# A change to a kernel

A Trainium2 kernel in raw Bass. Each change is traced through the code before it is run; then its result is given, and at the end why.

## The inputs

The reference program's inputs, by name, type and shape:

~~~text
L0_attn_u: float32 [2, 2048, 128]
L0_attn_in_proj_w: float32 [642, 128]
L0_attn_conv_w: float32 [384, 1, 4]
L0_attn_conv_b: float32 [384]
L0_attn_dt_bias: float32 [2]
L0_attn_A_log: float32 [2]
L0_attn_D_param: float32 [2]
L0_attn_norm_w: float32 [256]
L0_attn_out_proj_w: float32 [128, 256]
L0_ffn_gate_w: float32 [8, 128]
L0_ffn_w1: float32 [8, 341, 128]
L0_ffn_w2: float32 [8, 341, 128]
L0_ffn_w3: float32 [8, 128, 341]
~~~

## The kernel

This version passes the check below. Parts that the changes do not touch are left out, as marked.

~~~python
from contextlib import ExitStack
import concourse.bass as bass
from concourse import mybir
F32 = mybir.dt.float32
U32 = mybir.dt.uint32
I32 = mybir.dt.int32
ALU = mybir.AluOpType
ACT = mybir.ActivationFunctionType
AX = mybir.AxisListType
P = 128
LN_EPS = 1e-5
RMS_EPS = 1e-5
DECAY_FLOOR = -104.0
TOP_K = 2
OOB = 65535
def rolled(eng, n, head, tail, unroll, body, done=0):
    first = -(-head // unroll)
    last = (n - tail) // unroll
    for s in range(done, first * unroll):
        body(s // unroll, s % unroll)
    with eng.Fori(first, last, 1) as g:
        for u in range(unroll):
            body(g, u)
    for s in range(last * unroll, n):
        body(s // unroll, s % unroll)
def fixed(i):
    return isinstance(i, int)
def from_(i, k):
    return not fixed(i) or i >= k
def before(i, n):
    return not fixed(i) or i < n
def build(nc, u, in_projT, conv_w, conv_b, dt_bias, A_log, D_param, norm_w, out_projT, gateT, w1T, w2T, w3T, out):
    BATCH, SEQ, D = u.shape
    N = BATCH * SEQ
    TILES = N // P
    Q = 4
    KC = Q // BATCH
    QUADS = TILES // Q
    E, HID = w1T.shape[1], w1T.shape[2]
    DI = norm_w.shape[0] * norm_w.shape[1]
    HEADS = dt_bias.shape[0]
    CONV = conv_b.shape[0] * conv_b.shape[1]
    TAPS = conv_w.shape[2]
    DS = (CONV - DI) // 2
    CT = CONV // P
    HALO = TAPS - 1
    W = Q * P
    SL_ = KC * P
    NL = E + HEADS
    HC = -(-HID // P)
    BLOCKS = (N * TOP_K) // P + E
    ROW = D + 2
    XD = 4
    LAG = 3
    R8 = 8
    assert D == P and HEADS == 2 and DI == HEADS * P and DS == 64 and BLOCKS % R8 == 0 and CT == 3
    with ExitStack() as ctx:
        def sb(name, shape, dt=F32):
            return ctx.enter_context(nc.sbuf_tensor(name, shape, dt))
        def sem(name):
            return ctx.enter_context(nc.semaphore(name))
        def sems(name, n):
            return [sem(f"{name}{k}") for k in range(n)]
        sorted_rows = nc.dram_tensor("sorted_rows", [BLOCKS * P, ROW], F32, kind="Internal").ap()
        slot_rows = nc.dram_tensor("slot_rows", [N * TOP_K, D], F32, kind="Internal").ap()
        ecum_rows = nc.dram_tensor("ecum_rows", [TILES * HEADS, P], F32, kind="Internal").ap()
        ident = sb("ident", [P, P])
        upper = sb("upper", [P, P])
        after = sb("after", [P, P])
# ... lines 70 to 76 left out
        block_no = sb("block_no", [1, BLOCKS])
# ... lines 78 to 87 left out
        EW = 2 * HID + HC * D
# ... lines 89 to 94 left out
        dt_all = sb("dt_all", [P, TILES, HEADS])
        a_all = sb("a_all", [P, TILES, HEADS])
        w_end = sb("w_end", [P, TILES, HEADS])
        e_tot = sb("e_tot", [P, TILES])
        expert_off = sb("expert_off", [1, 2 + BLOCKS], I32)
        state = [[sb(f"state{b}{k}", [P, P]) for k in range(2)] for b in range(BATCH)]
        WORK = 24 * 1024 + 512
        work = sb("work", [P, WORK])
# ... lines 103 to 124 left out
        xdt = [carve([Q, HEADS, P]) for _ in range(2)]
        ed = [carve([W]) for _ in range(HEADS)]
        cd = [carve([W]) for _ in range(2)]
        ebc = [carve([Q, P]) for _ in range(2)]
        aU = carve([HEADS, W])
        en = [carve([E]) for _ in range(6)]
        be = carve([BLOCKS, E])
        bn = carve([BLOCKS])
# ... lines 133 to 144 left out
        FILL = 8
        fill = carve([FILL, ROW])
        lg = carve([TILES, NL])
        V = [carve([TILES, E]) for _ in range(4)]
        VT = [carve([E, TILES]) for _ in range(5)]
# ... lines 150 to 156 left out
        bw = carve([Q, HEADS, DS])
# ... lines 158 to 174 left out
        bank = [ctx.enter_context(nc.psum_tensor(f"bank{k}", [P, 512], F32)) for k in range(8)]
# ... lines 176 to 197 left out
        r_off = sem("expert_offsets_ready")
# ... lines 199 to 205 left out
        r_ecum = sem("ecum_ready")
        r_tot = sem("chunk_decays_ready")
        r_ecT = sem("ecum_transposed")
        r_ecS = sem("ecum_copied")
        r_ecD = sem("ecum_stored")
        r_wo = sem("w_out_ready")
        sc_in = sem("rows_scattered")
        p_pre, p_z, p_T, p_G, p_D, p_st, p_y, p_O = (
            sem(n) for n in ("conv_in_projected", "z_projected", "x_transposed", "bc_product", "decay_sums",
                             "state_added", "y_ready", "out_projected"))
        s_pre, s_z, s_xs, s_ed, s_sq = (sem(n) for n in ("pre_copied", "z_silued", "conv_silued", "decays_exped",
                                                         "squares_ready"))
        v_halo, v_tap, v_conv, v_xdt, v_bw, v_gT, v_mT, v_S, v_ye, v_yg, v_ms, v_out = (
            sem(n) for n in ("halo_copied", "tap_added", "conv_ready", "xdt_ready", "bw_ready", "gT_ready",
                             "mT_ready", "state_ready", "y_skip_added", "y_gated", "mean_square_ready",
                             "mamba_added"))
        g_sq = sem("squares_summed")
        g_rms, g_ce, g_aU = sem("rms_ready"), sem("ce_ready"), sem("aU_ready")
        e_in = sems("ecum_in", 2)
        c_in = sems("c_copied", 2)
        m_in = sems("block_in", R8)
        m_pad = sem("pad_zeroed")
        m_T, m_h1, m_h2, m_ta, m_o = (sem(n) for n in ("rows_transposed", "h1_ready", "h2_ready",
                                                       "act_transposed", "expert_out_ready"))
        m_xg, m_s, m_a, m_aT, m_yo = (sem(n) for n in ("rowsT_ready", "silu_ready", "act_ready", "actT_ready",
                                                       "expert_rows_ready"))
        m_out = sems("expert_rows_out", R8)
        y_in = sems("slots_in", QUADS)
# ... lines 234 to 236 left out
        def tiles_view(dram):
            return dram.rearrange("b (i k p) d -> i p b k d", k=KC, p=P)
# ... lines 239 to 242 left out
        DECAY_HEADS = [(1, bank[7]), (0, bank[4])]
        def quad(t, i):
            return t[:, bass.ds(Q * i, Q)]
        def take_over_b(eng):
            eng.wait_ge(a_row, TOP_K * QUADS)
            eng.wait_ge(f_out, 16 * BLOCKS // FILL)
            eng.wait_ge(r_ecD, 16)
            eng.wait_ge(r_dest, 1)
        @block.sync
        def _(sp):
            def load_x(g, w):
                i = XD * g + w
                if from_(i, XD):
                    sp.wait_ge(a_stats, i - XD + 1)
                for b in range(BATCH):
                    sp.dma_start(acc[:, bass.ds(Q * i + KC * b, KC), :],
                                 u_v[i][:, b]).then_inc(x_in[w], 16)
                if fixed(i) and i == 1:
                    sp.dma_start(w_small[:, 0:E], gateT).then_inc(wts_route, 16)
                    sp.dma_start(w_small[:, E:NL], in_projT[:, 2 * DI + 2 * DS:]).then_inc(wts_route, 16)
            def small_weights():
                sp.dma_start(b_dt[:, :], dt_bias.partition_broadcast(P)).then_inc(wts, 16)
                sp.dma_start(a_log[:, :], A_log.partition_broadcast(P)).then_inc(wts, 16)
                sp.dma_start(d_skip[:, :], D_param.partition_broadcast(P)).then_inc(wts, 16)
                sp.dma_start(w_norm[:, :], norm_w).then_inc(wts, 16)
                sp.dma_start(b_conv[:, :], conv_b).then_inc(wts, 16)
                sp.dma_start(w_conv[:, :, :], conv_w).then_inc(wts, 16)
                sp.dma_start(w_out[:, :, :], out_projT.rearrange("(h p) d -> p h d", p=P)).then_inc(wts, 16)
                sp.dma_start(w_in[:, :], in_projT).then_inc(wts, 16)
# ... lines 272 to 287 left out
            def feed(g, w):
# ... lines 289 to 292 left out
                for h in range(HEADS):
                    sp.dma_start(ebc[w][DS * h:DS * h + DS],
                                 src[h].partition_broadcast(DS)).then_inc(e_in[w], 16)
                sp.wait_ge(s_xs, 3 * i + 3)
                if from_(i, 2):
                    sp.wait_ge(p_G, i - 1)
                for h in range(HEADS):
                    sp.dma_start(cd[w][DS * h:DS * h + DS, :], bcT[w][DS:2 * DS, :]).then_inc(c_in[w], 16)
            rolled(sp, QUADS, 2, 0, 2, feed)
            sp.wait_ge(sc_in, 16 * TOP_K * TILES)
            sp.wait_ge(v_conv, CT * QUADS)
            sp.wait_ge(s_xs, CT * QUADS)
            def load_block(g, w):
                if from_(g, 1):
                    sp.wait_ge(m_out[w], 16 * g)
                j = R8 * g + w
                sp.dma_start(xin[w], sorted_v[j]).then_inc(m_in[w], 16)
            rolled(sp, BLOCKS, R8, 0, R8, load_block)
            for w in range(R8):
                sp.wait_ge(m_out[w], 16 * (BLOCKS // R8))
            for i in range(QUADS):
                for b in range(BATCH):
# ... lines 315 to 317 left out
        def _(gp):
            def tri(t, pattern, cm, op):
                gp.affine_select(out=t[:, :], in_=t[:, :], compare_op=op, fill=0.0, base=0,
                                 pattern=[[pattern, P]], channel_multiplier=cm).then_inc(c_done, 1)
# ... lines 322 to 346 left out
            def ln(g, w):
                i = XD * g + w
                gp.wait_ge(a_mv, i + 1)
                if from_(i, XD):
                    gp.wait_ge(a_norm, i - XD + 1)
                gp.tensor_tensor(ve[w], mean_var[w][:, :, 1], eps_c[:, :], ALU.add).then_inc(a_ve, 1)
                gp.tensor_tensor(nmean[w], mean_var[w][:, :, 0], minus_c[:, :], ALU.mult).then_inc(a_ve, 1)
                gp.wait_ge(a_ve, 2 * i + 2)
                gp.tensor_tensor(rstd[w], ve[w], neg_half[:, :], ALU.pow).then_inc(a_rstd, 1)
                gp.wait_ge(a_rstd, i + 1)
                gp.tensor_tensor(nbias[w], nmean[w], rstd[w], ALU.mult).then_inc(a_nb, 1)
# ... lines 358 to 360 left out
            def link(ins):
                steps[0] += 1
                ins.then_inc(g_link, 1)
                gp.wait_ge(g_link, steps[0])
            def wide2(t):
                return t.unsqueeze(1).to_broadcast([P, TILES, HEADS])
# ... lines 367 to 389 left out
            def make_aU(i):
                for h, _ in DECAY_HEADS:
                    if i >= 1:
                        gp.wait_ge(p_D, HEADS * i)
                    gp.tensor_tensor(aU[:, h, :].rearrange("p (m t) -> p m t", m=Q),
                                     upper[:, :].unsqueeze(1).to_broadcast([P, Q, P]),
                                     quad(a_all, i)[:, :, h].unsqueeze(2).to_broadcast([P, Q, P]),
                                     ALU.mult).then_inc(g_aU, 1)
            def make_ce(q):
                v = q % 2
                gp.wait_ge(c_in[v], 16 * HEADS * (q // 2 + 1))
                gp.wait_ge(e_in[v], 16 * HEADS * (q // 2 + 1))
                if q >= 1:
                    gp.wait_ge(p_y, KC * q)
                gp.tensor_tensor(ce, cd[v], ebc[v].rearrange("p m t -> p (m t)"), ALU.mult).then_inc(g_ce, 1)
            all_rows = [(s, r) for r in range(TILES) for s in range(TOP_K)]
            def scatter(n):
                for s, r in all_rows[:n]:
                    gp.indirect_dma_start(
                        out=sorted_rows, out_offset=bass.IndirectOffsetOnAxis(ap=dest[:, s, r:r + 1], axis=0),
                        in_=rows[:, s, r, :], in_offset=None).then_inc(sc_in, 16)
                del all_rows[:n]
            gp.wait_ge(r_a, 1)
            make_aU(0)
            make_aU(1)
            for i in range(1, QUADS + 2):
                if i == 1:
                    take_over_b(gp)
                if i >= 2:
                    gp.wait_ge(s_sq, HEADS * (i - 1))
                    if i >= 3:
                        gp.wait_ge(p_O, i - 2)
                    gp.tensor_tensor(sq_sum, sq[:, 0, :], sq[:, 1, :], ALU.add).then_inc(g_sq, 1)
                if 2 <= i < QUADS:
                    make_aU(i)
# ... lines 425 to 427 left out
                if i >= 2:
                    gp.wait_ge(v_ms, i - 1)
                    if i >= 4:
                        gp.wait_ge(v_out, i - 3)
                    gp.tensor_tensor(rms[i % 2], ms[i % 2], neg_half[:, :], ALU.pow).then_inc(g_rms, 1)
                if i > 1:
# ... lines 434 to 436 left out
            def put(g, w):
                gp.wait_ge(m_yo, R8 * g + w + 1)
                gp.wait_ge(m_in[w], 16 * (g + 1))
                gp.indirect_dma_start(
                    out=slot_rows, out_offset=bass.IndirectOffsetOnAxis(ap=xin[w][:, D + 1:D + 2].bitcast(U32), axis=0),
                    in_=yo[w], in_offset=None, bounds_check=bound, oob_is_err=False).then_inc(m_out[w], 16)
            for j in range(BLOCKS):
                put(j // R8, j % R8)
        @block.scalar
        def _(act):
            def norm(g, w):
                i = XD * g + w
                if from_(i, 2):
                    act.wait_ge(a_tr, i - 1)
                    act.activation(xnT[:, bass.ds(W * (i - 2), W)], bank[(w - 2) % XD][:, :],
                                   ACT.Copy).then_inc(a_cpT, 1)
                if before(i, QUADS):
                    act.wait_ge(a_nb, i + 1)
# ... lines 455 to 460 left out
            rolled(act, QUADS + 2, XD, 2, XD, norm)
            def evac_pre(g, w, cs):
                i = 2 * g + w
                for c in cs:
                    act.wait_ge(p_pre, CT * i + c + 1)
                    if from_(i, 1):
                        act.wait_ge(v_halo, i)
                        act.wait_ge(s_xs, CT * (i - 1) + c + 1)
                    act.activation(pre[w][:, c, :, HALO:],
                                   bank[c % 2][:, :].rearrange("p (b t) -> p b t", b=BATCH), ACT.Copy)
                    act.activation(conv[:, c, :], bank[c % 2][:, :], ACT.Copy,
                                   scale=w_conv[:, c, TAPS - 1:TAPS]).then_inc(s_pre, 1)
            def silu_z(g, w):
                i = 2 * g + w
                for h in range(HEADS):
                    act.wait_ge(p_z, HEADS * i + h + 1)
                    if from_(i, 2):
                        act.wait_ge(v_yg, HEADS * (i - 1))
                    act.activation(zs[w][:, h, :], bank[1 - h][:, :], ACT.Silu).then_inc(s_z, 1)
            def silu_conv(g, w):
                i = 2 * g + w
                for c in range(CT):
                    act.wait_ge(v_conv, CT * i + c + 1)
                    if from_(i, 2):
                        act.wait_ge(p_T, CT * (i - 1))
                        act.wait_ge(p_G, i - 1)
                        act.wait_ge(v_yg, HEADS * (i - 1))
                        act.wait_ge(g_ce, i - 1)
                    act.activation(xT[w][:, c, :] if c < HEADS else bcT[w], conv[:, c, :], ACT.Silu,
                                   bias=b_conv[:, c:c + 1]).then_inc(s_xs, 1)
# ... lines 491 to 493 left out
            f_.then_inc(r_wo, 1)
            act.activation(neg_a[:, :], a_log[:, :], ACT.Exp).then_inc(r_na, 1)
            act.wait_ge(r_abs, 1)
            act.activation(sp_[4], sp_[3], ACT.Exp, scale=-1.0).then_inc(r_exp, 1)
            evac_pre(0, 0, range(CT))
            act.wait_ge(r_d, 1)
            act.activation(ex_top, tn[2], ACT.Exp).then_inc(r_ex, 1)
            act.wait_ge(r_cum, 1)
            C2 = TILES * HEADS
            act.activation(ecum.rearrange("p r h -> p (r h)"), bank[3][:, 0:C2], ACT.Exp).then_inc(r_ecum, 1)
            act.activation(w_end[:, :, :].rearrange("p r h -> p (r h)"), bank[3][:, C2:2 * C2], ACT.Exp)
            for h in range(HEADS):
                t = act.activation(e_tot[DS * h:DS * h + DS, :],
                                   bank[3][DS * h:DS * h + DS, 2 * C2 + h:3 * C2:HEADS], ACT.Exp)
            t.then_inc(r_tot, 1)
            act.wait_ge(r_ecT, 1)
            act.activation(ecT[0:C2, :], bank[2][0:C2, 0:P], ACT.Copy).then_inc(r_ecS, 1)
            act.wait_ge(a_row, TOP_K * QUADS)
            act.wait_ge(a_lg, QUADS)
            silu_z(0, 0)
            silu_conv(0, 0)
            def scan(g, w):
                i = 2 * g + w
                q, r = i - 1, i - 2
                if from_(i, 1) and before(i, QUADS + 1):
                    for n, (h, src) in enumerate(DECAY_HEADS):
                        act.wait_ge(p_D, HEADS * q + n + 1)
                        if from_(i, 2):
                            act.wait_ge(v_mT, HEADS * (q - 1) + n + 1)
                        act.activation(ed[h], src[:, :], ACT.Exp).then_inc(s_ed, 1)
                if from_(i, 2):
                    if fixed(i) and i == 2:
                        take_over_b(act)
                    for h in range(HEADS):
                        act.wait_ge(v_yg, HEADS * r + h + 1)
                        if from_(i, 3):
                            act.wait_ge(g_sq, r)
                        act.activation(sq[:, h, :], yg[:, h, :], ACT.Square).then_inc(s_sq, 1)
                if before(i, QUADS):
                    evac_pre(g, w, range(CT))
                    silu_z(g, w)
                    silu_conv(g, w)
            rolled(act, QUADS + 1, 4, 1, 2, scan, done=1)
            def evac_rows(i, w):
                v = w % 2
                act.wait_ge(m_T, i + 1)
                if from_(i, 2):
                    act.wait_ge(m_h2, i - 1)
                act.activation(xg[v], bank[2 + v][:, 0:P], ACT.Copy).then_inc(m_xg, 1)
            for w in range(2):
                evac_rows(w, w)
            scan(QUADS // 2, 1)
            def moe(g, w):
                j = R8 * g + w
                v = w % 2
                if before(j, BLOCKS):
                    act.wait_ge(m_h1, j + 1)
                    if from_(j, 2):
                        act.wait_ge(m_a, j - 1)
                    act.activation(s1[v][:, 0:HID], bank[v][:, 0:HID], ACT.Silu).then_inc(m_s, 1)
                if from_(j, 1) and before(j + 1, BLOCKS):
                    evac_rows(j + 1, w + 1)
                if from_(j, 2):
                    o = (w - 2) % R8
                    act.wait_ge(m_o, j - 1)
                    if from_(j, R8 + 2):
                        act.wait_ge(m_out[o], 16 * (g if w >= 2 else g - 1))
                    act.activation(yo[o], bank[4][:, 0:D], ACT.Copy).then_inc(m_yo, 1)
            rolled(act, BLOCKS + 2, R8 + 2, 3, R8, moe)
            for i in range(QUADS):
                act.wait_ge(f_res, i + 1)
                for b in range(BATCH):
                    act.dma_start(out_v[i][:, b], res[i][:, KC * b:KC * b + KC, :]).then_inc(o_out, 16)
            act.wait_ge(o_out, 16 * BATCH * QUADS)
        @block.vector
        def _(ve_):
            link_n = [0]
            def link(ins):
                link_n[0] += 1
                ins.then_inc(v_link, 1)
                ve_.wait_ge(v_link, link_n[0])
            ve_.memset(fill.rearrange("p q r -> p (q r)"), 0.0).then_inc(f_set, 1)
            ve_.wait_ge(f_set, 1)
            ve_.memset(fill[:, :, D + 1].bitcast(U32), OOB).then_inc(f_meta, 1)
            ve_.memset(w_exp_v[(HID % P) // 32 * 32:, :, EW - D:], 0.0).then_inc(w3_zero, 1)
            for b in range(BATCH):
                s = ve_.memset(state[b][0][:, :], 0.0)
            s.then_inc(s_zero, 1)
            def ln(g, w):
# ... lines 583 to 589 left out
                def copy_rows(s):
                    ve_.tensor_copy(quad(rows[:, s], i - LAG)[:, :, 0:D], xn[o]).then_inc(a_row, 1)
                if from_(i, LAG):
                    ve_.wait_ge(a_norm, i - LAG + 1)
# ... lines 594 to 611 left out
            def wide(t, n, width):
                return t.unsqueeze(2).to_broadcast([P, n, width])
            def mid(t, n, width):
                return t.unsqueeze(1).to_broadcast([P, n, width])
            def halo(g, w):
                i, v = 2 * g + w, 1 - w
                ve_.wait_ge(s_pre, CT * i)
                ve_.tensor_copy(pre[w][:, :, :, 0:HALO].rearrange("p s b t -> p (s b) t"),
                                pre[v][:, :, :, SL_:SL_ + HALO].rearrange("p s b t -> p (s b) t")
                                ).then_inc(v_halo, 1)
            def conv_taps(g, w, c):
                i = 2 * g + w
                if c == 0:
                    ve_.wait_ge(v_halo, i + 1)
                o = conv[:, c, :].rearrange("p (b t) -> p b t", b=BATCH)
                for k in range(HALO):
                    if k == 0:
                        ve_.wait_ge(s_pre, CT * i + c + 1)
                    else:
                        ve_.wait_ge(v_tap, (HALO - 1) * (CT * i + c) + k)
                    ve_.scalar_tensor_tensor(out=o, in0=pre[w][:, c, :, k:k + SL_], scalar=w_conv[:, c, k:k + 1],
                                             in1=o, op0=ALU.mult, op1=ALU.add
                                             ).then_inc(v_tap if k < HALO - 1 else v_conv, 1)
            for w in range(2):
                h0 = ve_.memset(pre[w][:, :, :, 0:HALO].rearrange("p s b t -> p (s b) t"), 0.0)
            h0.then_inc(v_halo, 1)
            ve_.wait_ge(c_done, 11 + TOP_K * BATCH)
            ve_.wait_ge(a_lg, QUADS)
# ... lines 640 to 653 left out
            ve_.tensor_tensor(VT[0], hot[0].rearrange("p r e -> p e r"), hot[1].rearrange("p r e -> p e r"),
                              ALU.add).then_inc(r_mask, 1)
            ve_.wait_ge(r_den, 1)
            ve_.reciprocal(sp_[6], sp_[5]).then_inc(r_inv, 1)
# ... lines 658 to 689 left out
            def state_step(q, k):
                if k == 0:
                    ve_.wait_ge(p_st, q + 1)
                    if from_(q, 1):
                        ve_.wait_ge(p_y, KC * q)
                        ve_.wait_ge(v_S, KC * q)
                    else:
                        ve_.wait_ge(s_zero, 1)
                else:
                    ve_.wait_ge(p_y, KC * q + 1)
                    ve_.wait_ge(v_S, KC * q + 1)
                for b in range(BATCH):
                    m = KC * b + k
                    s = ve_.scalar_tensor_tensor(
                        out=state[b][1 - k][:, :], in0=state[b][k][:, :],
                        scalar=e_tot[:, bass.ds(Q * q + m, 1)], in1=bank[7][:, P * m:P * m + P],
                        op0=ALU.mult, op1=ALU.add)
                s.then_inc(v_S, 1)
            def gate(r, w):
                for h in range(HEADS):
                    ve_.wait_ge(p_y, KC * (r + 1))
                    if from_(r, 1):
                        ve_.wait_ge(p_O, r)
                        ve_.wait_ge(s_sq, HEADS * r)
                    ve_.scalar_tensor_tensor(out=yg[:, h, :], in0=xT[w][:, h, :], scalar=d_skip[:, h:h + 1],
                                             in1=bank[5 + h][:, :], op0=ALU.mult, op1=ALU.add).then_inc(v_ye, 1)
                for h in range(HEADS):
                    ve_.wait_ge(v_ye, HEADS * r + h + 1)
                    ve_.wait_ge(s_z, HEADS * r + h + 1)
                    ve_.tensor_tensor(yg[:, h, :], yg[:, h, :], zs[w][:, h, :], ALU.mult).then_inc(v_yg, 1)
            def mean_square(r, w, sums):
                ve_.wait_ge(p_O, r + 1)
                if from_(r, 2):
                    ve_.wait_ge(g_rms, r - 1)
                ve_.tensor_scalar(ms[w], sums[:, 0:Q], 1.0 / DI, RMS_EPS, ALU.mult, ALU.add).then_inc(v_ms, 1)
            def add_mamba(r, w):
                ve_.wait_ge(g_rms, r + 1)
                for m in range(Q):
                    a = acc[:, Q * r + m, :]
                    o = ve_.scalar_tensor_tensor(out=a, in0=bank[4][:, P * m:P * m + P],
                                                 scalar=rms[w][:, m:m + 1], in1=a, op0=ALU.mult, op1=ALU.add)
                o.then_inc(v_out, 1)
            def scan(g, w):
                i = 2 * g + w
                q, r, v = i - 1, i - 2, 1 - w
                has_q = from_(i, 1) and before(i, QUADS + 1)
                has_r = from_(i, 2)
                has_i = before(i, QUADS)
                if has_r:
                    gate(r, w)
                if has_q:
                    for h in range(HEADS):
                        ve_.wait_ge(p_T, CT * q + h + 1)
                        if from_(i, 3):
                            ve_.wait_ge(p_y, KC * (q - 1))
                        ve_.tensor_tensor(xdt[v][:, :, h, :], bank[2 + h][:, :].rearrange("p (m t) -> p m t", m=Q),
                                          quad(dt_all, q)[:, :, h].unsqueeze(2).to_broadcast([P, Q, P]),
                                          ALU.mult).then_inc(v_xdt, 1)
                    ve_.wait_ge(p_T, CT * q + 3)
                    if from_(i, 2):
                        ve_.wait_ge(p_st, q)
                    else:
                        take_over_b(ve_)
                    for h in range(HEADS):
                        b_ = ve_.tensor_tensor(bw[:, :, h, :], bank[2][:, :].rearrange("p (m n) -> p m n", m=Q)[:, :, 0:DS],
                                               quad(w_end, q)[:, :, h].unsqueeze(2).to_broadcast([P, Q, DS]), ALU.mult)
                    b_.then_inc(v_bw, 1)
                if has_i:
                    halo(g, w)
                    conv_taps(g, w, 0)
                if has_q:
                    ve_.wait_ge(p_G, q + 1)
                    ve_.tensor_tensor(gT.rearrange("p (m t) -> p m t", m=Q),
                                      bank[3][:, :].rearrange("p (m t) -> p m t", m=Q),
                                      mid(upper[:, :], Q, P), ALU.mult).then_inc(v_gT, 1)
                if has_i:
                    conv_taps(g, w, 1)
                if has_q:
                    ve_.wait_ge(v_gT, q + 1)
                    for n, (h, _) in enumerate(DECAY_HEADS):
                        ve_.wait_ge(s_ed, HEADS * q + n + 1)
                        if from_(i, 2):
                            ve_.wait_ge(p_y, KC * q)
                        ve_.tensor_tensor(mT[h], ed[h], gT, ALU.mult).then_inc(v_mT, 1)
                if has_q:
                    state_step(q, 0)
                if has_i:
                    conv_taps(g, w, 2)
                if has_r:
                    mean_square(r, w, bank[2])
                if has_q:
                    state_step(q, 1)
                if has_r:
                    add_mamba(r, w)
            rolled(ve_, QUADS + 1, 4, 1, 2, scan, done=1)
            link(ve_.tensor_tensor(be[0:1], block_no[:, :].unsqueeze(2).to_broadcast([1, BLOCKS, E]),
                                   en[4][0:1].unsqueeze(1).to_broadcast([1, BLOCKS, E]), ALU.is_ge))
            link(ve_.tensor_reduce(bn[0:1], be[0:1], AX.X, ALU.add))
            link(ve_.tensor_scalar(bn[0:1], bn[0:1], float(E - 1), None, ALU.min))
            ve_.memset(expert_off[:, 0:2], 0.0)
            ve_.tensor_scalar(expert_off[:, 2:], bn[0:1], float(EW), None, ALU.mult).then_inc(r_off, 1)
            ve_.wait_ge(s_xs, CT * QUADS)
            for v in range(2):
                z = ve_.memset(am[v][:, HID:], 0.0)
            z.then_inc(m_pad, 1)
            gate(QUADS - 1, 1)
            def moe(g, w):
                j = R8 * g + w
                v = w % 2
                if from_(j, 1) and before(j, BLOCKS + 1):
                    ve_.wait_ge(m_ta, j)
                    if from_(j, 3):
                        ve_.wait_ge(m_o, j - 2)
                    ve_.tensor_copy(amT[1 - v], bank[7][:, 0:HC * P]).then_inc(m_aT, 1)
                if before(j, BLOCKS):
                    ve_.wait_ge(m_h2, j + 1)
                    ve_.wait_ge(m_s, j + 1)
                    if from_(j, 2):
                        ve_.wait_ge(m_ta, j - 1)
                    ve_.scalar_tensor_tensor(out=am[v][:, 0:HID], in0=bank[5 + v][:, 0:HID],
                                             scalar=xin[w][:, D:D + 1], in1=s1[v][:, 0:HID],
                                             op0=ALU.mult, op1=ALU.mult).then_inc(m_a, 1)
            moe(0, 0)
            moe(0, 1)
            mean_square(QUADS - 1, 1, bank[3])
            add_mamba(QUADS - 1, 1)
            rolled(ve_, BLOCKS + 1, 3, 1, R8, moe, done=2)
            ve_.wait_ge(m_yo, BLOCKS)
            for w in range(R8):
                ve_.wait_ge(m_out[w], 16 * (BLOCKS // R8))
            for i in range(QUADS):
                ve_.wait_ge(y_in[i], 16 * BATCH)
                ve_.tensor_tensor(res[i], ys[i][:, :, 0, :], ys[i][:, :, 1, :], ALU.add).then_inc(f_sum, 1)
                ve_.wait_ge(f_sum, i + 1)
                ve_.tensor_tensor(res[i], res[i], quad(acc, i), ALU.add).then_inc(f_res, 1)
        @block.tensor
        def _(pe):
# ... lines 827 to 850 left out
            def project_conv(g, w, c):
                i = 2 * g + w
                if c < 2 and from_(i, 1):
                    pe.wait_ge(s_z, HEADS * (i - 1) + 2 - c)
                if c == 2:
                    pe.wait_ge(s_pre, CT * i + 1)
                pe.matmul(bank[c % 2][:, :], w_in[:, DI + P * c:DI + P * c + P], xnT[:, bass.ds(W * i, W)],
                          start=True, stop=True).then_inc(p_pre, 1)
            def project_z(g, w, h):
                i = 2 * g + w
                pe.wait_ge(s_pre, CT * i + 2 + h)
                pe.matmul(bank[1 - h][:, :], w_in[:, P * h:P * h + P], xnT[:, bass.ds(W * i, W)],
                          start=True, stop=True).then_inc(p_z, 1)
            for c in range(CT):
                project_conv(0, 0, c)
# ... lines 866 to 869 left out
            pe.matmul(bank[5][:, 0:E * TILES], earlier[:, :], mask, start=True, stop=True)
            pe.matmul(bank[6][:, 0:E * TILES], ones[:, :], mask, start=True, stop=True).then_inc(r_cnt, 1)
            pe.wait_ge(r_a, 1)
            C2 = TILES * HEADS
            a2 = a_all[:, :, :].rearrange("p r h -> p (r h)")
            for k, t in enumerate((upper, after, ones)):
                s = pe.matmul(bank[3][:, C2 * k:C2 * k + C2], t[:, :], a2, start=True, stop=True)
            s.then_inc(r_cum, 1)
            pe.wait_ge(r_ecum, 1)
            pe.transpose(bank[2][0:C2, 0:P], ecum.rearrange("p r h -> p (r h)"), ident[:, :]).then_inc(r_ecT, 1)
            pe.wait_ge(r_tot, 1)
            pe.wait_ge(r_ecS, 1)
            def scan(g, w):
                i = 2 * g + w
                q, r, v = i - 1, i - 2, 1 - w
                has_q = from_(i, 1) and before(i, QUADS + 1)
                if has_q:
                    for n, (h, to) in enumerate(DECAY_HEADS):
                        pe.wait_ge(g_aU, HEADS * q + n + 1)
                        if from_(i, 2) and n == 0:
                            pe.wait_ge(v_S, KC * q)
                        if from_(i, 3) and n == 1:
                            pe.wait_ge(v_out, r)
                        pe.matmul(to[:, :], after[:, :], aU[:, h, :], start=True, stop=True).then_inc(p_D, 1)
                if has_q:
                    for h in range(HEADS):
                        pe.wait_ge(s_xs, CT * q + h + 1)
                        if from_(i, 2):
                            pe.wait_ge(v_bw if h == 0 else v_gT, q)
                        if from_(i, 3) and h == 0:
                            pe.wait_ge(v_ms, r)
                        for m in range(Q):
                            t = pe.transpose(bank[2 + h][:, P * m:P * m + P], xT[v][:, h, P * m:P * m + P], ident[:, :])
                        t.then_inc(p_T, 1)
                if before(i, QUADS):
                    project_conv(g, w, 0)
                if has_q:
                    pe.wait_ge(s_xs, CT * q + 3)
                    pe.wait_ge(v_xdt, HEADS * q + 1)
                    for m in range(Q):
                        t = pe.transpose(bank[2][:, P * m:P * m + P], bcT[v][:, P * m:P * m + P], ident[:, :])
                    t.then_inc(p_T, 1)
                if before(i, QUADS):
                    project_conv(g, w, 1)
                if has_q:
                    pe.wait_ge(c_in[v], 16 * HEADS * (g + w))
                    pe.wait_ge(v_xdt, HEADS * q + 2)
                    for m in range(Q):
                        t = pe.matmul(bank[3][:, P * m:P * m + P], bcT[v][0:DS, P * m:P * m + P],
                                      cd[v][0:DS, P * m:P * m + P], start=True, stop=True)
                    t.then_inc(p_G, 1)
                if before(i, QUADS):
                    project_conv(g, w, 2)
                if before(i, QUADS):
                    project_z(g, w, 0)
                if has_q:
                    pe.wait_ge(v_xdt, HEADS * (q + 1))
                    pe.wait_ge(v_bw, q + 1)
                    pe.wait_ge(s_ed, HEADS * q + 1)
                    for m in range(Q):
                        for h in range(HEADS):
                            t = pe.matmul(bank[7][DS * h:DS * h + DS, P * m:P * m + P], bw[:, m, h, :],
                                          xdt[v][:, m, h, :], start=True, stop=True)
                    t.then_inc(p_st, 1)
                if from_(i, 2):
                    pe.wait_ge(v_yg, HEADS * (r + 1))
                    pe.wait_ge(r_wo, 1)
                    pe.wait_ge(g_sq, r + 1)
                    if has_q:
                        pe.wait_ge(s_ed, HEADS * q + 2)
                        pe.wait_ge(v_bw, q + 1)
                    else:
                        pe.wait_ge(m_xg, 2)
                    for m in range(Q):
                        for h in range(HEADS):
                            pe.matmul(bank[4][:, P * m:P * m + P], yg[:, h, P * m:P * m + P], w_out[:, h, :],
                                      start=(h == 0), stop=(h == HEADS - 1))
                        t = pe.matmul(bank[2 if has_q else 3][:, m:m + 1], sq_sum[:, P * m:P * m + P], ones[:, 0:1],
                                      start=True, stop=True)
                    t.then_inc(p_O, 1)
                if before(i, QUADS):
                    project_z(g, w, 1)
                if has_q:
                    pe.wait_ge(v_mT, HEADS * (q + 1))
                    pe.wait_ge(g_ce, q + 1)
                    if from_(i, 2):
                        pe.wait_ge(v_ye, HEADS * q)
                    else:
                        pe.wait_ge(r_dest, 1)
                        pe.wait_ge(s_zero, 1)
                    for k in range(KC):
                        if k > 0:
                            pe.wait_ge(v_S, KC * q + k)
                        elif from_(i, 2):
                            pe.wait_ge(v_S, KC * q)
                        for b in range(BATCH):
                            m = KC * b + k
                            for h in range(HEADS):
                                o = bank[5 + h][:, P * m:P * m + P]
                                pe.matmul(o, xdt[v][:, m, h, :], mT[h][:, P * m:P * m + P], start=True, stop=False)
                                t = pe.matmul(o, state[b][k][DS * h:DS * h + DS, :],
                                              ce[DS * h:DS * h + DS, P * m:P * m + P], start=False, stop=True)
                        t.then_inc(p_y, 1)
            rolled(pe, QUADS + 1, 4, 1, 2, scan, done=1)
            pe.wait_ge(wts_moe, 16 * (2 + HC))
            pe.wait_ge(r_off, 1)
            def turn_rows(g, w):
                j = R8 * g + w
                v = w % 2
                pe.wait_ge(m_in[w], 16 * (g + 1))
                if from_(j, 2):
                    pe.wait_ge(m_xg, j - 1)
                if fixed(j) and j == 3:
                    pe.wait_ge(v_ms, QUADS)
                pe.transpose(bank[2 + v][:, 0:P], xin[w][:, 0:D], ident[:, :]).then_inc(m_T, 1)
            pe.wait_ge(v_bw, QUADS)
            pe.wait_ge(v_gT, QUADS)
            pe.wait_ge(v_ms, QUADS - 1)
            pe.wait_ge(s_z, HEADS * QUADS)
            for w in range(2):
                turn_rows(0, w)
            offs = []
            def moe(g, w):
                j = R8 * g + w
                v = w % 2
                if w == 0:
                    n = R8 + 2 if before(j, BLOCKS) else 2
                    _, offs[:] = nc.values_load_multi_w_load_instructions(
                        expert_off[0:1, bass.ds(R8 * g, n)], engines=[mybir.EngineType.PE],
                        min_val=0, max_val=(E - 1) * EW,
                        skip_runtime_bounds_check_because="VectorE has clamped the expert to 0 .. E - 1")
                if before(j, BLOCKS):
                    off = offs[w + 2]
                    pe.wait_ge(m_xg, j + 1)
                    if from_(j, 2):
                        pe.wait_ge(m_s, j - 1)
                    pe.matmul(bank[v][:, 0:HID], xg[v], w_exp[:, bass.ds(off, HID)], start=True, stop=True
                              ).then_inc(m_h1, 1)
                    if from_(j, 2):
                        pe.wait_ge(m_a, j - 1)
                    elif j == 0:
                        pe.wait_ge(v_ye, HEADS * QUADS)
                    pe.matmul(bank[5 + v][:, 0:HID], xg[v], w_exp[:, bass.ds(off + HID, HID)], start=True, stop=True
                              ).then_inc(m_h2, 1)
                if from_(j, 1) and before(j + 1, BLOCKS):
                    turn_rows(g if w < R8 - 1 else g + 1, (w + 1) % R8)
                if from_(j, 1) and before(j, BLOCKS + 1):
                    pe.wait_ge(m_a, j)
                    if not from_(j, 2):
                        pe.wait_ge(m_pad, 1)
                    if from_(j, 2):
                        pe.wait_ge(m_aT, j - 1)
                    else:
                        pe.wait_ge(v_S, KC * QUADS)
                    for k in range(HC):
                        t = pe.transpose(bank[7][:, P * k:P * k + P], am[1 - v][:, P * k:P * k + P], ident[:, :])
                    t.then_inc(m_ta, 1)
                if from_(j, 2):
                    off = offs[w]
                    pe.wait_ge(m_aT, j - 1)
                    if from_(j, 3):
                        pe.wait_ge(m_yo, j - 2)
                    else:
                        pe.wait_ge(v_out, QUADS)
                    for k in range(HC):
                        t = pe.matmul(bank[4][:, 0:D], amT[v][:, P * k:P * k + P],
                                      w_exp[:, bass.ds(off + 2 * HID + D * k, D)], start=(k == 0), stop=(k == HC - 1))
                    t.then_inc(m_o, 1)
# ... lines 1038 to 1041 left out
def kernel(**inputs):
# ... lines 1043 to 1064 left out
    for name, x in laid.items():
        x = np.ascontiguousarray(x)
        arrays["in_" + name] = x
        args.append(nc.dram_tensor("in_" + name, x.shape, mybir.dt.from_np(x.dtype), kind="ExternalInput").ap())
    out = nc.dram_tensor("out_0", laid["u"].shape, F32, kind="ExternalOutput").ap()
# ... lines 1070 to 1073 left out
~~~

## The check

Each version is built for the chip and then run in the instruction-level simulator with its race detector on. The run must end, and the outputs must be finite and agree with the reference within bounds. A version can fail by a data race, a semaphore race, a deadlock, NaN or inf, wrong values, a read of memory that it has not written, or a refusal by the build. The simulator fills memory that was never written with NaN and refuses most reads of bytes that still belong to an earlier tile. The race detector takes semaphore waits and drains, with what follows from them, as order. Queue order serves between TensorE's matmuls and transposes, except in the row-tile case below; on another engine it does not order a compute instruction's write after an earlier compute instruction's read, whatever the distance. It also counts as data races, when nothing orders them, two engines on one PSUM bank and 32-partition quadrant, reads included; two matmuls from different row tiles of one tiling mode into one bank and quadrant; and two Pool instructions in which different Q7 cores both read or both write the same 16 partitions, the cores being counted from each operand's start partition. A wait on an engine's compute instruction covers its earlier compute instructions. Most reads of SBUF or PSUM bytes last written under another tensor's name are refused, padding included.

## Change 1, to the kernel above

~~~diff
--- before.py
+++ after.py
@@ -215,10 +215,10 @@
                              "state_added", "y_ready", "out_projected"))
         s_pre, s_z, s_xs, s_ed, s_sq = (sem(n) for n in ("pre_copied", "z_silued", "conv_silued", "decays_exped",
                                                          "squares_ready"))
-        v_halo, v_tap, v_conv, v_xdt, v_bw, v_gT, v_mT, v_S, v_ye, v_yg, v_ms, v_out = (
-            sem(n) for n in ("halo_copied", "tap_added", "conv_ready", "xdt_ready", "bw_ready", "gT_ready",
-                             "mT_ready", "state_ready", "y_skip_added", "y_gated", "mean_square_ready",
-                             "mamba_added"))
+        s_xdt, s_bw = sem("xdt_ready"), sem("bw_ready")
+        v_halo, v_tap, v_conv, v_gT, v_mT, v_S, v_ye, v_yg, v_ms, v_out = (
+            sem(n) for n in ("halo_copied", "tap_added", "conv_ready", "gT_ready", "mT_ready", "state_ready",
+                             "y_skip_added", "y_gated", "mean_square_ready", "mamba_added"))
         g_sq = sem("squares_summed")
         g_rms, g_ce, g_aU = sem("rms_ready"), sem("ce_ready"), sem("aU_ready")
         e_in = sems("ecum_in", 2)
@@ -514,21 +514,49 @@
             silu_conv(0, 0)
             def scan(g, w):
                 i = 2 * g + w
-                q, r = i - 1, i - 2
-                if from_(i, 1) and before(i, QUADS + 1):
-                    for n, (h, src) in enumerate(DECAY_HEADS):
-                        act.wait_ge(p_D, HEADS * q + n + 1)
-                        if from_(i, 2):
-                            act.wait_ge(v_mT, HEADS * (q - 1) + n + 1)
-                        act.activation(ed[h], src[:, :], ACT.Exp).then_inc(s_ed, 1)
+                q, r, v = i - 1, i - 2, 1 - w
+                has_q = from_(i, 1) and before(i, QUADS + 1)
+                has_i = before(i, QUADS)
+                def decays(n):
+                    h, src = DECAY_HEADS[n]
+                    act.wait_ge(p_D, HEADS * q + n + 1)
+                    if from_(i, 2):
+                        act.wait_ge(v_mT, HEADS * (q - 1) + n + 1)
+                    act.activation(ed[h], src[:, :], ACT.Exp).then_inc(s_ed, 1)
+                if has_q:
+                    decays(0)
+                    for h in range(HEADS):
+                        act.wait_ge(p_T, CT * q + h + 1)
+                        if from_(i, 3):
+                            act.wait_ge(p_y, KC * (q - 1))
+                        for m in range(Q):
+                            t = act.activation(xdt[v][:, m, h, :], bank[2 + h][:, P * m:P * m + P], ACT.Copy,
+                                               scale=quad(dt_all, q)[:, m, h:h + 1])
+                        t.then_inc(s_xdt, 1)
+                if has_i:
+                    evac_pre(g, w, (0,))
+                if has_q:
+                    decays(1)
+                    act.wait_ge(p_T, CT * q + 3)
+                    if from_(i, 2):
+                        act.wait_ge(p_st, q)
+                    else:
+                        take_over_b(act)
+                    for m in range(Q):
+                        for h in range(HEADS):
+                            t = act.activation(bw[:, m, h, :], bank[2][:, P * m:P * m + DS], ACT.Copy,
+                                               scale=quad(w_end, q)[:, m, h:h + 1])
+                    t.then_inc(s_bw, 1)
+                if has_i:
+                    evac_pre(g, w, (1,))
                 if from_(i, 2):
-                    if fixed(i) and i == 2:
-                        take_over_b(act)
                     for h in range(HEADS):
                         act.wait_ge(v_yg, HEADS * r + h + 1)
                         if from_(i, 3):
                             act.wait_ge(g_sq, r)
                         act.activation(sq[:, h, :], yg[:, h, :], ACT.Square).then_inc(s_sq, 1)
+                if has_i:
+                    evac_pre(g, w, (2,))
                 if before(i, QUADS):
                     evac_pre(g, w, range(CT))
                     silu_z(g, w)
@@ -717,6 +745,13 @@
                     ve_.wait_ge(v_ye, HEADS * r + h + 1)
                     ve_.wait_ge(s_z, HEADS * r + h + 1)
                     ve_.tensor_tensor(yg[:, h, :], yg[:, h, :], zs[w][:, h, :], ALU.mult).then_inc(v_yg, 1)
+            def expert_offsets():
+                link(ve_.tensor_tensor(be[0:1], block_no[:, :].unsqueeze(2).to_broadcast([1, BLOCKS, E]),
+                                       en[4][0:1].unsqueeze(1).to_broadcast([1, BLOCKS, E]), ALU.is_ge))
+                link(ve_.tensor_reduce(bn[0:1], be[0:1], AX.X, ALU.add))
+                link(ve_.tensor_scalar(bn[0:1], bn[0:1], float(E - 1), None, ALU.min))
+                ve_.memset(expert_off[:, 0:2], 0.0)
+                ve_.tensor_scalar(expert_off[:, 2:], bn[0:1], float(EW), None, ALU.mult).then_inc(r_off, 1)
             def mean_square(r, w, sums):
                 ve_.wait_ge(p_O, r + 1)
                 if from_(r, 2):
@@ -737,27 +772,14 @@
                 has_i = before(i, QUADS)
                 if has_r:
                     gate(r, w)
-                if has_q:
-                    for h in range(HEADS):
-                        ve_.wait_ge(p_T, CT * q + h + 1)
-                        if from_(i, 3):
-                            ve_.wait_ge(p_y, KC * (q - 1))
-                        ve_.tensor_tensor(xdt[v][:, :, h, :], bank[2 + h][:, :].rearrange("p (m t) -> p m t", m=Q),
-                                          quad(dt_all, q)[:, :, h].unsqueeze(2).to_broadcast([P, Q, P]),
-                                          ALU.mult).then_inc(v_xdt, 1)
-                    ve_.wait_ge(p_T, CT * q + 3)
-                    if from_(i, 2):
-                        ve_.wait_ge(p_st, q)
-                    else:
-                        take_over_b(ve_)
-                    for h in range(HEADS):
-                        b_ = ve_.tensor_tensor(bw[:, :, h, :], bank[2][:, :].rearrange("p (m n) -> p m n", m=Q)[:, :, 0:DS],
-                                               quad(w_end, q)[:, :, h].unsqueeze(2).to_broadcast([P, Q, DS]), ALU.mult)
-                    b_.then_inc(v_bw, 1)
+                if from_(i, 3):
+                    add_mamba(r - 1, v)
                 if has_i:
                     halo(g, w)
                     conv_taps(g, w, 0)
                 if has_q:
+                    if not from_(i, 2):
+                        take_over_b(ve_)
                     ve_.wait_ge(p_G, q + 1)
                     ve_.tensor_tensor(gT.rearrange("p (m t) -> p m t", m=Q),
                                       bank[3][:, :].rearrange("p (m t) -> p m t", m=Q),
@@ -775,24 +797,19 @@
                     state_step(q, 0)
                 if has_i:
                     conv_taps(g, w, 2)
+                elif has_q:
+                    expert_offsets()
                 if has_r:
                     mean_square(r, w, bank[2])
                 if has_q:
                     state_step(q, 1)
-                if has_r:
-                    add_mamba(r, w)
             rolled(ve_, QUADS + 1, 4, 1, 2, scan, done=1)
-            link(ve_.tensor_tensor(be[0:1], block_no[:, :].unsqueeze(2).to_broadcast([1, BLOCKS, E]),
-                                   en[4][0:1].unsqueeze(1).to_broadcast([1, BLOCKS, E]), ALU.is_ge))
-            link(ve_.tensor_reduce(bn[0:1], be[0:1], AX.X, ALU.add))
-            link(ve_.tensor_scalar(bn[0:1], bn[0:1], float(E - 1), None, ALU.min))
-            ve_.memset(expert_off[:, 0:2], 0.0)
-            ve_.tensor_scalar(expert_off[:, 2:], bn[0:1], float(EW), None, ALU.mult).then_inc(r_off, 1)
             ve_.wait_ge(s_xs, CT * QUADS)
             for v in range(2):
                 z = ve_.memset(am[v][:, HID:], 0.0)
             z.then_inc(m_pad, 1)
             gate(QUADS - 1, 1)
+            add_mamba(QUADS - 2, 0)
             def moe(g, w):
                 j = R8 * g + w
                 v = w % 2
@@ -883,19 +900,20 @@
                 i = 2 * g + w
                 q, r, v = i - 1, i - 2, 1 - w
                 has_q = from_(i, 1) and before(i, QUADS + 1)
+                def decays(n):
+                    h, to = DECAY_HEADS[n]
+                    pe.wait_ge(g_aU, HEADS * q + n + 1)
+                    if from_(i, 2) and n == 0:
+                        pe.wait_ge(v_S, KC * q)
+                    if from_(i, 3) and n == 1:
+                        pe.wait_ge(v_out, r)
+                    pe.matmul(to[:, :], after[:, :], aU[:, h, :], start=True, stop=True).then_inc(p_D, 1)
                 if has_q:
-                    for n, (h, to) in enumerate(DECAY_HEADS):
-                        pe.wait_ge(g_aU, HEADS * q + n + 1)
-                        if from_(i, 2) and n == 0:
-                            pe.wait_ge(v_S, KC * q)
-                        if from_(i, 3) and n == 1:
-                            pe.wait_ge(v_out, r)
-                        pe.matmul(to[:, :], after[:, :], aU[:, h, :], start=True, stop=True).then_inc(p_D, 1)
-                if has_q:
+                    decays(0)
                     for h in range(HEADS):
                         pe.wait_ge(s_xs, CT * q + h + 1)
                         if from_(i, 2):
-                            pe.wait_ge(v_bw if h == 0 else v_gT, q)
+                            pe.wait_ge(s_bw if h == 0 else v_gT, q)
                         if from_(i, 3) and h == 0:
                             pe.wait_ge(v_ms, r)
                         for m in range(Q):
@@ -904,8 +922,9 @@
                 if before(i, QUADS):
                     project_conv(g, w, 0)
                 if has_q:
+                    decays(1)
                     pe.wait_ge(s_xs, CT * q + 3)
-                    pe.wait_ge(v_xdt, HEADS * q + 1)
+                    pe.wait_ge(s_xdt, HEADS * q + 1)
                     for m in range(Q):
                         t = pe.transpose(bank[2][:, P * m:P * m + P], bcT[v][:, P * m:P * m + P], ident[:, :])
                     t.then_inc(p_T, 1)
@@ -913,7 +932,7 @@
                     project_conv(g, w, 1)
                 if has_q:
                     pe.wait_ge(c_in[v], 16 * HEADS * (g + w))
-                    pe.wait_ge(v_xdt, HEADS * q + 2)
+                    pe.wait_ge(s_xdt, HEADS * q + 2)
                     for m in range(Q):
                         t = pe.matmul(bank[3][:, P * m:P * m + P], bcT[v][0:DS, P * m:P * m + P],
                                       cd[v][0:DS, P * m:P * m + P], start=True, stop=True)
@@ -923,8 +942,8 @@
                 if before(i, QUADS):
                     project_z(g, w, 0)
                 if has_q:
-                    pe.wait_ge(v_xdt, HEADS * (q + 1))
-                    pe.wait_ge(v_bw, q + 1)
+                    pe.wait_ge(s_xdt, HEADS * (q + 1))
+                    pe.wait_ge(s_bw, q + 1)
                     pe.wait_ge(s_ed, HEADS * q + 1)
                     for m in range(Q):
                         for h in range(HEADS):
@@ -937,9 +956,10 @@
                     pe.wait_ge(g_sq, r + 1)
                     if has_q:
                         pe.wait_ge(s_ed, HEADS * q + 2)
-                        pe.wait_ge(v_bw, q + 1)
+                        pe.wait_ge(s_bw, q + 1)
                     else:
                         pe.wait_ge(m_xg, 2)
+                        pe.wait_ge(v_out, r)
                     for m in range(Q):
                         for h in range(HEADS):
                             pe.matmul(bank[4][:, P * m:P * m + P], yg[:, h, P * m:P * m + P], w_out[:, h, :],
@@ -982,7 +1002,7 @@
                 if fixed(j) and j == 3:
                     pe.wait_ge(v_ms, QUADS)
                 pe.transpose(bank[2 + v][:, 0:P], xin[w][:, 0:D], ident[:, :]).then_inc(m_T, 1)
-            pe.wait_ge(v_bw, QUADS)
+            pe.wait_ge(s_bw, QUADS)
             pe.wait_ge(v_gT, QUADS)
             pe.wait_ge(v_ms, QUADS - 1)
             pe.wait_ge(s_z, HEADS * QUADS)
~~~

### Trace

1. Hunks in diff order.
- Semaphores: `v_xdt`, `v_bw` are replaced by `s_xdt`, `s_bw`.
- ScalarE `scan`: a `decays(n)` helper; xdt (from banks 2 and 3) and bw (from bank 2) are now ScalarE copies with a per-partition scale; `evac_pre` is called with (0,), (1,) and (2,) at three places; the Square part moves later. The context lines `if before(i, QUADS): evac_pre(g, w, range(CT))` stay, followed by `silu_z` and so on.
- VectorE: an `expert_offsets()` function, called in the trip without `has_i`; the xdt/bw block is removed; `add_mamba` is delayed by one trip; `take_over_b` moves before gT; `add_mamba(QUADS - 2, 0)` is added after the loop.
- TensorE: `decays(0)` and `decays(1)` are split around the transposes; `v_xdt`/`v_bw` waits become `s_xdt`/`s_bw`; one added `v_out` wait in the branch without q; the wait before `turn_rows` is renamed.

2. Semaphore names. Every printed use of `v_xdt` and `v_bw` is renamed. Counts match: two `s_xdt` and one `s_bw` per q. No old name is left in the printed lines.

3. ScalarE xdt. `act.activation(xdt[v][:, m, h, :], bank[2 + h][:, P * m:P * m + P], ACT.Copy, scale=quad(dt_all, q)[:, m, h:h + 1])` has a [P, 1] fp32 scale, which the Trainium skill's ScalarE page allows as a pointer operand, and a PSUM read of 128 fp32. It waits `p_T >= CT*q + h + 1`. Reuse of xdt[v] is covered by `p_y >= KC*(q - 1)` from i = 3. Who writes `dt_all` is left out; `w_end` is written by ScalarE before `r_tot`, TensorE waits `r_tot` before its scan, and ScalarE waits `p_D` from that scan, so the write is covered.

4. Bank 2 reuse on TensorE. The bcT transposes overwrite bank 2 after `s_xdt >= 2q + 1`, which the ScalarE copy for h = 0 raises. bank 3 is overwritten by p_G matmuls after `s_xdt >= 2q + 2`. The next quad's transposes wait `s_bw >= q`. These close.

5. Delayed `add_mamba`. At i = 3 VectorE adds r - 1 = 0 with rms[v], v = 0: parity agrees. TensorE `decays(1)` at i = 3 waits `v_out >= 1` before writing bank 4, and VectorE reaches that increment after `gate(1, 1)`, which waits `p_y` of the previous trip. Last trip i = QUADS adds QUADS - 3; the extra call adds QUADS - 2; the final one adds QUADS - 1. Every quad is added once, and no cycle appears.

6. `evac_pre` on ScalarE: how often does it run per trip? In the new text, with i = 1 (before QUADS), the calls are `evac_pre(g, w, (0,))`, `evac_pre(g, w, (1,))`, `evac_pre(g, w, (2,))`, and then the retained `evac_pre(g, w, range(CT))`. Each column c is thus evacuated twice. `s_pre` is 3 after the prologue; the first pass takes it to 4, 5, 6 and the second to 7, 8, 9, where the consumers count `CT * i + c + 1` with three per trip.

7. What does the second pass wait for? Its waits are `p_pre >= CT*i + c + 1` (4, 5, 6), `v_halo >= 1`, `s_xs >= c + 1`. All were already met by the first pass, so nothing new holds it back.

8. SBUF conflict. The second pass for c = 0 writes `conv[:, 0, :]` and `pre[1][:, 0, :, HALO:]` again. VectorE in `conv_taps(0, 1, 0)` at i = 1 waits `s_pre >= 4`, met by the first pass, and then reads `pre[1]` and reads and writes `conv[:, 0, :]` in HALO steps, raising `v_tap` and `v_conv`. Does ScalarE wait on `v_conv` before the second write? The first wait on it is in `silu_conv`, after the second pass. Could another wait order it indirectly? Between first evac 0 and second evac 0, ScalarE waits `p_D >= 2`, `p_T >= 3`, the four of `take_over_b`, `p_pre >= 5` and `p_pre >= 6`, with `v_halo >= 1`, `s_xs >= 2` and `s_xs >= 3`. TensorE's path to its counts among those uses `g_aU`, `s_xs`, `s_xdt`, `c_in`, `s_z`, `s_pre >= 4`; none of them, nor `v_halo >= 1`, is raised by the tap instructions of trip 1. So the write and VectorE's accesses are unordered.

9. PSUM conflict. The second pass for c = 1 reads bank 1. TensorE's `project_z(g, w, 0)` waits `s_pre >= CT*1 + 2 = 5`, which the first evac of c = 1 meets, and writes `bank[1]`. Nothing orders this matmul with the second read of bank 1: ScalarE waits on `p_z` only in `silu_z`, later. That is two engines on one bank and quadrant, which the Trainium skill's PSUM page calls a collision. The second pass for c = 0 would also read bank 0 while it holds the c = 2 projection, so the values would be wrong in addition.

10. Does a deadlock come before? With `s_pre` ahead, waits are only met early. At i = 1, TensorE passes `decays(0)`, two transposes (s_xs 1, 2), `project_conv` 0 (s_z 2), `decays(1)`, the bcT transposes (s_xdt 1), and so on; ScalarE's order follows it: p_D 1, p_T 1 and 2, p_pre 4, p_D 2, p_T 3, p_pre 5, p_pre 6. `project_conv` 2 needs `s_pre >= 4`, given by evac 0, and `c_in`, whose feed waits on `s_xs` 3, already raised. No cycle.

11. From trip 2 it gets worse: `s_pre` is 9 at the start, so `project_conv` c = 2 (`s_pre >= 7`) no longer waits for evac 0 of that trip before it overwrites bank 0.

12. Is this a semaphore race instead? All `s_pre` increments come from ScalarE in queue order, and a wait names a threshold that one ordered sequence meets, so that kind does not arise.

13. Weighing. The doubled evacuation is certain in trip i = 1, on every schedule, since no chain of waits orders the second writes of `conv` and `pre`, or the bank 1 read, with VectorE and TensorE. Wrong values would follow later, at the comparison. The forecast is that the race detector stops the version on a data race.

Verdict before the run: it fails with a data race (chance of passing: 2 in 100).

### Result

The version failed with a data race.

~~~text
RaceCondition: Single-core race (core 0)
WRITE(work) without proper synchronization with prior op READ(work) which is DVE instruction #145, but this WRITE is only synchronized with DVE instructions through #143.
Prior Instruction I-2294 : DVE TensorScalarPtr wait:S[pre_copied]>=4 out=[dt.float32@work_set+3108:[[25088, 128], [1, 512]]] in=[dt.float32@work_set+1554:[[25088, 128], [259, 2], [1, 256]], dt.float32@w_conv_set:[[12, 128], [1, 1]], dt.float32@work_set+3108:[[25088, 128], [1, 512]]] op0=AluOpType.mult reverse0=False op1=AluOpType.add reverse1=False apply_transpose=False is_tensor_scalar_addr=False is_scalar_tensor_tensor=True is_tensor_tensor_scan=False negate_second_output=False  update:S[tap_added]++1
Current Instruction I-1095 : ACT Activation wait:S[conv_silued]>=1 out=[dt.float32@work_set+1557:[[25088, 128], [259, 2], [1, 256]]] in=[dt.float32@bank0_set:[[512, 128], [1, 512]], 0, 1, 0] func=ActivationFunctionType.Copy 
~~~

## Trying a fix

Steps 6 to 8 found it. I-1095 is the second evacuation of c = 0 into `pre[1]` (1557 = 1554 + HALO) from bank 0; I-2294, DVE #145, is the first tap, released at `pre_copied` 4 and still unordered. The retained `evac_pre(g, w, range(CT))` must go; the three single-column calls already cover the quad.

~~~diff
--- before.py
+++ after.py
@@ -559,5 +559,4 @@
                     evac_pre(g, w, (2,))
                 if before(i, QUADS):
-                    evac_pre(g, w, range(CT))
                     silu_z(g, w)
                     silu_conv(g, w)
~~~

Each column is evacuated once, so `s_pre` rises by three a trip and the thresholds of `halo`, `conv_taps`, `project_conv` and `project_z` fit again. The bank 0 and 1 conflicts go too. The delayed `add_mamba`, the split decays and the `gT` reuse, now ordered through TensorE's `v_mT` wait, trace clean. The remaining risk is `work` overlays in left-out lines, which the moved `expert_offsets` or the new ScalarE writers could touch, and it is small. Chance of passing: 88 in 100.

The patched version passed the check.

The run confirms that the doubled call was the whole fault; the patched version was not run on a chip. The patch cures it by deleting the repeat, adds no wait, and keeps the moved copies, the split decays and the delayed `add_mamba`. Nothing of the change's aim is given up, and no other printed place needs the same mending. The forecast's worry about `work` overlays rested on left-out lines, and no overlay fault appeared.

## Why change 1 failed

The rule is the check's: a write must be synchronized after an earlier read on another engine. Before the change each column was evacuated once per trip, and the previous trip's `silu_conv`, which waits on `v_conv`, stood between the taps and the next write.

A chip would be harmed too (not run): the second column 0 copy comes after `p_pre` >= 6, when bank 0 already holds column 2 or z, so `conv` and `pre` get wrong data.

The trace in hindsight. Steps 6 to 8 decided it and hold. The message names the second write to `pre[1]`, not the one to `conv`.

The bank 1 conflict of step 9 is not named by the message; it comes from the same repeated call, and the patched version does not have it. The early `project_conv` of step 11 goes the same way.

The passing run bears out steps 3 to 5 in this check: the xdt and bw move, the delayed `add_mamba` and the split `decays`. Step 3 rested on a left-out writer of `dt_all`, step 10 partly on the left-out part of `feed`.

To carry over. When a change splits one looped call into several placed calls, check that the original call is gone, and recount the increments per trip against what the consumers wait for. A repeat whose waits are already met is held back only by its own engine's earlier instructions and by what those waited for.
